# A change to a kernel

A Trainium2 kernel in raw Bass. Each change is traced through the code before it is run; then its result is given, and at the end why.

## The kernel

This version passes the check below. Parts that the changes do not touch are left out, as marked.

~~~python
from contextlib import ExitStack
import numpy as np
import concourse.bass as bass
from concourse import mybir
ALU = mybir.AluOpType
ACT = mybir.ActivationFunctionType
AX = mybir.AxisListType
F32, F16, BF16, I32 = mybir.dt.float32, mybir.dt.float16, mybir.dt.bfloat16, mybir.dt.int32
P = 128
WSCALE = 1024.0
KBOOST = 32.0
EPS = 1e-5
# ... lines 13 to 15 left out
class Signal:
    def __init__(self, sem, name, per):
        self.sem, self.name, self.per, self.seen = sem, name, per, {}
    def up(self, I, n=1):
        self.seen[I.id] = self.seen.get(I.id, 0) + n
        return self.sem, n
    def at(self, I, n):
# ... lines 23 to 33 stand in the diff
class PsumPlan:
    def __init__(self, pools, sections, tiles_of, outer, slow):
        slots = [s for p in pools.values() for s in p]
        self.tile, fills, frees = {}, dict.fromkeys(slots, 0), dict.fromkeys(slots, 0)
        self.per_loop = {}
        for sec in sections:
            turn = {p: {s: n - len(slots_) for n, s in enumerate(slots_)} for p, slots_ in pools.items()}
            now = 0
            open_until = dict.fromkeys(slots, -1)
            last_step = {(step[1].id, key): n for n, step in enumerate(sec.steps["PE"]) for key, _, _ in tiles_of(step)}
            f0, e0 = dict(fills), dict(frees)
            for n, step in enumerate(sec.steps["PE"]):
                for key, pool, n_free in tiles_of(step):
                    if n_free is None:
                        s = self.tile[(sec.name, step[1].id) + key][0]
                    else:
                        s = min((s for s in turn[pool] if open_until[s] <= n), key=turn[pool].get)
                        open_until[s] = last_step[(step[1].id, key)]
                    turn[pool][s] = now = now + 1
                    if key[0] in slow:
                        turn[pool][s] += slow[key[0]]
                    if n_free is None:
                        continue
                    self.tile[(sec.name, step[1].id) + key] = (s, fills[s], frees[s], n_free)
                    fills[s] += 1
                    frees[s] += n_free
            rounds = sec.loop[1] - sec.loop[0] if sec.loop else 1
            self.per_loop[sec.name] = {s: (fills[s] - f0[s], frees[s] - e0[s]) for s in slots}
            for s in slots:
                fills[s] = f0[s] + rounds * (fills[s] - f0[s])
                frees[s] = e0[s] + rounds * (frees[s] - e0[s])
        self.per_outer = {s: (fills[s], frees[s]) for s in slots}
ENGINES = ("PE", "ACT", "DVE", "POOL", "SP")
def woven(order, **streams):
    found = {}
    for engine in ENGINES:
        found[engine] = []
        for word in (order if isinstance(order, str) else order[engine]).split():
            stream, step = word.split(".")
            kind, *r = step.split(",")
            if stream in streams:
                found[engine].append((kind, streams[stream], *[int(v) for v in r]))
    return found
def joined(*parts):
    return {engine: [step for part in parts for step in part[engine]] for engine in ENGINES}
class Phase:
    def __init__(self, nc, ctx, name, counts, pools, sections, tiles_of, outer=1, slow={}):
        self.nc, self.ctx, self.name, self.counts = nc, ctx, name, counts
        self.sections, self.outer = sections, outer
        self.plan = PsumPlan(pools, sections, tiles_of, outer, slow)
        self.signals = {}
        slots = [s for p in pools.values() for s in p]
        self.full = {s: ctx.enter_context(nc.semaphore(f"{name}_full_{s}")) for s in slots}
        self.free = {s: ctx.enter_context(nc.semaphore(f"{name}_free_{s}")) for s in slots}
    def new_signal(self, name):
        s = Signal(self.ctx.enter_context(self.nc.semaphore(f"{self.name}_{name}")), name,
                   self.counts.get((self.name, name), 1))
        self.signals[name] = s
        return s
    def start_credits(self, eng):
        for s in list(self.signals.values()):
            eng.sem_inc(s.sem, 1)
        for s in list(self.full.values()) + list(self.free.values()):
            eng.sem_inc(s, 1)
    def measured(self):
        out = {}
        for n, s in self.signals.items():
            seen = set(s.seen.values())
            assert len(seen) == 1, (n, s.seen)
            out[(self.name, n)] = seen.pop()
        return out
# ... lines 105 to 109 left out
class Walk:
    def __init__(self, phase, eng, name, batches_per_outer=0):
        self.ph, self.eng, self.name, self.bpo = phase, eng, name, batches_per_outer
    def run(self, steps, layer=None):
        for sec in self.ph.sections:
            if sec.loop:
                with self.eng.Fori(sec.loop[0], sec.loop[1]) as i:
                    self.body(sec, steps, i, layer)
            else:
                self.body(sec, steps, None, layer)
    def body(self, sec, steps, i, layer):
        self.sec, self.i, self.layer = sec, i, layer
        for step in sec.steps[self.name]:
            kind, I, *args = step
# ... lines 124 to 130 stand in the diff
            steps[kind](I, *args)
    def _count(self, s, base, which):
        v = base
# ... lines 134 to 138 left out
    def is_full(self, *key):
        s, fills, _, _ = self.ph.plan.tile[(self.sec.name, self.I.id) + key]
        return At((self.ph.full[s], self._count(s, fills, 0) + 2), fills)
    def is_free(self, *key):
        s, _, frees, _ = self.ph.plan.tile[(self.sec.name, self.I.id) + key]
        return At((self.ph.free[s], self._count(s, frees, 1) + 1), frees)
    def is_drained(self, *key):
        s, _, frees, n_free = self.ph.plan.tile[(self.sec.name, self.I.id) + key]
# ... lines 147 to 162 left out
    for _ in range(3):
# ... lines 164 to 179 left out
    base = ((idx + f32(0.4 * Dh)) / f32(1.4 * Dh)).astype(np.float64)
    power = ((t - T // 2) / f32(window // 2)).astype(np.float64)
    scale = base[None, :] ** power[:, None]
    scale = np.concatenate([scale, scale], -1)
# ... lines 184 to 197 left out
def full_attention_phase(nc, counts, x, w_qkv, w_out, out, attn_res):
    B, T, D = x.shape
    NT, NC = T // P, D // P
    H = 16
    DH = D // H
# ... lines 203 to 207 left out
    HB = DH // 2
    KR = 3 * DH
    S = P // 2
    cos, sin = rope_tables(T, DH)
    cos_d = nc.inline_tensor(cos, name="rope_cos").ap()
    sin_d = nc.inline_tensor(sin, name="rope_sin").ap()
    last = B - 1
    order = {
        "PE": """T.M2,3,0,0 B.M1,0,0 B.M1,0,1 T.M2,3,0,1 T.M2,3,1,0 T.M2,3,1,1 T.MV,3,0,0 T.MV,3,0,1 B.M1,1,0 T.MV,3,1,0 T.MV,3,1,1
               T.M2,3,2,0 B.M1,1,1 B.M1,2,0 T.M2,3,2,1 B.M1,2,1 T.MV,3,2,0 T.MV,3,2,1 T.M2,3,3,0 T.M2,3,3,1 B.M1,3,0 T.MV,3,3,0
               B.M1,3,1 B.M1,4,0 A.XT B.M1,4,1 B.MM,0 T.MV,3,3,1 T.MO,3 B.M1,5,0 B.M1,5,1 A.PQ,0 T.MT A.PQ,1 B.M1,6,0 T.MP B.M2,0,0,0
               B.M2,0,0,1 B.M1,6,1 B.MV,0,0,0 B.MV,0,0,1 B.M2,0,1,0 B.M1,7,0 B.M2,0,1,1 B.M1,7,1 B.M2,0,2,0 B.M2,0,2,1 B.MV,0,1,0
               B.MV,0,1,1 B.M1,8,0 B.M2,0,3,0 B.M1,8,1 B.MM,1 B.M1,9,0 A.PV B.M1,9,1 B.M2,0,3,1 B.MV,0,2,0 B.MV,0,2,1 B.M1,10,0
# ... lines 221 to 239 left out
    def a(name, par, add, first=False):
        return Inst(name, par, add, first)
    sections = [
        Section("start", woven(order, A=a("A_0", 0, lambda i: 0, True))),
        Section("first", joined(woven(order, B=a("B_0", 0, lambda i: 0), A=a("A_1", 1, lambda i: 1)),
                                woven(order, B=a("B_1", 1, lambda i: 1), T=a("T_0", 0, lambda i: 0), A=a("A_2", 0, lambda i: 2)))),
        Section("pairs", joined(woven(order, B=a("B_even", 0, lambda i: i * 2), T=a("T_odd", 1, lambda i: i * 2 - 1),
                                      A=a("A_odd", 1, lambda i: i * 2 + 1)),
# ... lines 248 to 254 left out
    pools = {"pair": ["p0", "p1", "p2"], "acc": ["o0", "o1"]}
# ... lines 256 to 269 left out
    with ExitStack() as ctx:
        def sb(name, shape, dt):
            return ctx.enter_context(nc.sbuf_tensor("m_" + name, shape, dt))
        ph = Phase(nc, ctx, "m", counts, pools, sections, tiles_of)
        psum = {s: ctx.enter_context(nc.psum_tensor("m_" + s, [P, 1024], F32)) for s in pools["pair"]}
        psum |= {s: ctx.enter_context(nc.psum_tensor("m_" + s, [P, 512], F32)) for s in pools["acc"]}
        wq_h, wq_l = sb("wq_h", [P, NC, 3 * D], F16), sb("wq_l", [P, NC, 3 * D], F16)
        wo_h, wo_l = sb("wo_h", [P, NC, D], F16), sb("wo_l", [P, NC, D], F16)
        cos_t, sin_t = sb("cos", [P, T], F32), sb("sin", [P, 2, T], F32)
# ... lines 279 to 286 left out
        hi, lo = [[sb(f"{n}{r}", [P, 2, T], F16) for r in range(2)] for n in ("hi", "lo")]
        QT, KT = [[sb(f"{n}{p}", [P, NP2, T], F16) for p in range(2)] for n in ("QT", "KT")]
# ... lines 289 to 291 left out
        OT = [sb(f"OT{r}", [P, T], F32) for r in range(2)]
# ... lines 293 to 304 left out
        hi_ready, lo_ready, stacked = ph.new_signal("hi_ready"), ph.new_signal("lo_ready"), ph.new_signal("stacked")
# ... lines 306 to 309 left out
        w_hi, const_done = [ctx.enter_context(nc.semaphore("m_" + n)) for n in ("w_hi", "const_done")]
        sp_held = ctx.enter_context(nc.semaphore("m_sp_held"))
        ones_done = ctx.enter_context(nc.semaphore("m_ones_done"))
        w_lo, ident_done = [ctx.enter_context(nc.semaphore("m_" + n)) for n in ("w_lo", "ident_done")]
# ... lines 314 to 499 left out
                dve.tensor_tensor(xT_l[:].rearrange("p c t -> p (c t)"), psum[w.slot("XT")][:, :],
                                  xT_h[:].rearrange("p c t -> p (c t)"), ALU.subtract)\
# ... lines 502 to 615 left out
def layers_phase(nc, counts, wqkv, q_scale, k_scale, wo, ln_g, ln_b, w1, b1, w2, b2, out, attn_res):
    B, T, D = out.shape
    L = wqkv.shape[0]
    NT, NC = T // P, D // P
    W = P
    INNER = wo.shape[1]
    H = 8
    DH = INNER // H
    NP_ = H // 2
    HID = w2.shape[1]
    NF = -(-HID // P)
    TAIL = HID - (NF - 1) * P
    NK = 2 * (NT - 1) * W + W
    G32 = 32
    HALF = P // 2
# ... lines 631 to 639 stand in the diff
               C.OT,0 C.PV,3 N.XH C.OT,1 C.WO,0 C.WO,1 C.WO,2 C.WO,3""",
        "ACT": """C.V,0 C.V,1 C.V,2 C.V,3 A.XT C.ST,0 A.QK,0 C.ST,1 A.QK,1 C.ST,2 A.QK,2 C.ST,3 A.QK,3 F.W1,0 F.W1,1 F.H1,0 F.W1,2
               F.H1,1 F.W1,3 F.H1,2 F.W1,4 F.H1,3 F.W1,5 C.LM F.H1,4 F.H1,5 A.HI,0 C.L2,0 C.L2,1 C.L2,2 C.L2,3 C.OT,0 A.HI,1 N.XH
               C.OT,1 A.HI,2 A.HI,3""",
        "DVE": """A.XT A.QK,0 A.QK,1 A.QK,2 A.QK,3 F.W1,0 F.W1,1 C.L1,0 C.L1,1 F.W1,2 C.L1,2 C.L1,3 C.LM A.RN F.W1,3 F.W1,4 F.W1,5
               F.W2,0 N.LN F.W2,1 F.W2,2 A.SH,0 C.PV,0 C.PV,1 C.PV,2 C.OT,0 C.PV,3 N.XH C.OT,1 C.WO,0 C.WO,1 C.WO,2 C.WO,3 A.SH,1
               A.SH,2 N.ZB A.SH,3""",
        "POOL": """A.QK,0 A.QK,1 A.QK,2 A.QK,3 F.H1,0 F.H1,1 F.H1,2 A.NM,0 F.H1,3 F.H1,4 F.H1,5 A.SQ,0 C.L2,0 C.L2,1 A.NM,1 C.L2,2 C.L2,3
# ... lines 648 to 671 stand in the diff
            "ST": lambda: [(("STa", *r), "pair", 1), (("STb", *r), "pair", 1)],
            "L1": lambda: [(("L1", 2 * r[0] + e), "pair", 1) for e in range(2)],
            "LM": lambda: [(("LM",), "pair", 1)],
# ... lines 675 to 679 left out
            "W1": lambda: [(("W1", *r), "pair", 1)],
            "W2": lambda: [(("W2",), "pair", 1 if r[0] == 0 else None)],
        }.get(kind, lambda: [])()
# ... lines 683 to 689 stand in the diff
        w1_h, w1_l = sb("w1_h", [P, NC, 2 * HID], F16), sb("w1_l", [P, NC, 2 * HID], F16)
        w2_h, w2_l = sb("w2_h", [P, NF, D], F16), sb("w2_l", [P, NF, D], F16)
# ... lines 692 to 703 stand in the diff
        klt = [sb(f"klt{t}", [P, INNER], F16) for t in range(NT)]
        qkt = sb("qkt", [P, 2 * H + NP_, T], F16)
        QT, KH, KL = qkt[:, 0:H], qkt[:, H:2 * H], qkt[:, 2 * H:]
        vl = sb("vl", [P, NT, H, DH + 1], F32)
        negm, negm4, mT = sb("negm", [P, NT, H], BF16), sb("negm4", [P, NT, P // G32, G32], BF16), sb("mT", [P, T], BF16)
        Pall = sb("Pl", [P, 4, NK], F32)
        Pl = [Pall[:, r, :] for r in range(4)]
        rden, on = sb("rden", [P, NP_, 2, NT], F32), sb("on", [P, NT, INNER], F32)
        oT_h, oT_l = sb("oT_h", [P, NP_, T], F16), sb("oT_l", [P, NP_, T], F16)
        x1, x1s, xb = sb("x1", [P, NT, D], F32), sb("x1s", [P, NT, D // 2], F32), sb("xb", [P, NT, D], F32)
        stats, mv = sb("stats", [P, NT, 2, 6], F32), sb("mv", [P, NT, 2], F32)
# ... lines 715 to 733 stand in the diff
        negm_ready = S("negm_ready")
        rn_ready, vl_ready = S("rn_ready"), S("vl_ready")
        x1_ready, shifted, ar_loaded, xb_ready, z_ready = S("x1_ready"), S("shifted"), S("ar_loaded"), S("xb_ready"), S("z_ready")
        ln_link, xh_ready, xhT_h_ready = S("ln_link"), S("xh_ready"), S("xhT_h_ready")
        g_ready, hh_ready, hl_ready, y_stored = S("g_ready"), S("hh_ready"), S("hl_ready"), S("y_stored")
        q_lo_ready, hs_ready, masked = S("q_lo_ready"), S("hs_ready"), S("masked")
        xT_ready, xhT_ready, xr_loaded = S("xT_ready"), S("xhT_ready"), S("xr_loaded")
        sp_held = ctx.enter_context(nc.semaphore("f_sp_held"))
        const_done, mask_zero, mask_done = [ctx.enter_context(nc.semaphore("f_" + n)) for n in ("const_done", "mask_zero", "mask_done")]
# ... lines 743 to 745 left out
        block = ctx.enter_context(nc.Block())
        def q_hi(r):
# ... lines 748 to 769 stand in the diff
                        for c in range(NC):
# ... lines 771 to 778 stand in the diff
                for c in range(NC):
                    for t in range(NT):
# ... lines 781 to 783 left out
            def xt(I):
                to_columns("XT", xs, x_loaded.at(I, 16))
            def qk(I, t):
                pe.wait_ge(*xT_ready.at(I, 1))
                pe.wait_ge(*w.is_free("QK", t))
# ... lines 789 to 814 left out
                tiles = [psum[w.slot("L1", 2 * hp + e)] for e in range(2)]
# ... lines 816 to 894 left out
            def w1_(I, f):
                pe.wait_ge(*xhT_ready.at(I, 1))
                pe.wait_ge(*w.is_free("W1", f))
# ... lines 898 to 902 left out
                mm.then_inc(*w.fills("W1", f))
            def w2_(I, part):
                if part == 0:
                    pe.wait_ge(*w.is_free("W2"))
                pe.wait_ge(*hl_ready.at(I, NF * (part + 1) // 3))
# ... lines 908 to 932 stand in the diff
                act.activation(xT_h[:, :, 1:T + 1], psum[w.slot("XT")][:, :].rearrange("p (c t) -> p c t", c=NC), ACT.Copy)\
                    .then_inc(*xT_h_ready.up(I))
            def qk(I, t):
                act.wait_ge(*w.is_full("QK", t))
                if t > 0:
                    act.wait_ge(*ss_ready.at(I, t))
                act.activation(sq[:], psum[w.slot("QK", t)][:, :], ACT.Square).then_inc(*sq_ready.up(I))
            def v_(I, t):
                act.wait_ge(*w.is_full("V", t))
                act.activation(vl[:, t, :, 0:DH], psum[w.slot("V", t)][:, 0:INNER].rearrange("p (h d) -> p h d", h=H), ACT.Copy,
                               scale=1 / WSCALE).then_inc(*w.frees("V", t))
                if t == NT - 1:
                    act.wait_ge(*w.is_drained("V", t))
                    act.activation(mark_a[:], mark_a[:], ACT.Copy).then_inc(*vl_ready.up(I))
# ... lines 947 to 971 left out
            def ot(I, half):
                act.wait_ge(*w.is_full("OT", half))
                act.activation(oT_h[:, 2 * half:2 * half + 2, :].rearrange("p c t -> p (c t)"), psum[w.slot("OT", half)][:, :], ACT.Copy)\
                    .then_inc(*oT_h_ready.up(I))
            def xh_(I):
                act.wait_ge(*w.is_full("XH"))
                act.activation(xhT_h[:].rearrange("p c t -> p (c t)"), psum[w.slot("XH")][:, :], ACT.Copy).then_inc(*xhT_h_ready.up(I))
            def w1_(I, f):
                n = rows(f)
                act.wait_ge(*w.is_full("W1", f))
                act.activation(G[f % 2][0:n, :], psum[w.slot("W1", f)][0:n, T:2 * T], ACT.Gelu, bias=bias[0:n, 1, f:f + 1],
                               scale=1 / WSCALE).then_inc(*g_ready.up(I))
            def h1(I, f):
                n = rows(f)
                act.wait_ge(*w.is_drained("W1", f))
# ... lines 987 to 998 stand in the diff
            dve.memset(x1s[:].rearrange("p t d -> p (t d)"), 0.0).then_inc(const_done, 1)
            for m in (xT_h, xT_l):
                dve.memset(m[:, :, 0:2], 0.0)
            for m in (hT_h, hT_l, w2_h, w2_l):
                dve.memset(m[:, NF - 1, :], 0.0)
            dve.memset(mark_a[:], 0.0)
# ... lines 1005 to 1030 stand in the diff
                dve.tensor_tensor(bias[0:TAIL, :, NF - 1], wb[0:TAIL, :, NF - 1], b1_t[0:TAIL, :, NF - 1], ALU.add)\
# ... lines 1032 to 1044 stand in the diff
                                  xT_h[:, :, 1:T + 1], ALU.subtract).then_inc(*w.frees("XT"))
                dve.memset(mark_x[:], 0.0).then_inc(*xT_ready.up(I))
            def qk(I, t):
                ps = psum[w.slot("QK", t)]
                dve.wait_ge(*sq_ready.at(I, t + 1))
                dve.tensor_reduce(ss[:, t, :], sq[:].rearrange("p (h d) -> p h d", d=DH), AX.X, ALU.add).then_inc(*ss_ready.up(I))
                if t == 0:
                    dve.wait_ge(*q_lo_ready.before(I, 1))
# ... lines 1053 to 1082 left out
                    dve.tensor_reduce(negm[:, :, h], psum[w.slot("L1", h)][:, :].rearrange("p (n k) -> p n k", n=NT),
                                      AX.X, ALU.max, negate=True).then_inc(*w.frees("L1", h))
# ... lines 1085 to 1095 left out
            def ot(I, half):
                dve.wait_ge(*oT_h_ready.at(I, half + 1))
                dve.tensor_tensor(oT_l[:, 2 * half:2 * half + 2, :].rearrange("p c t -> p (c t)"), psum[w.slot("OT", half)][:, :],
                                  oT_h[:, 2 * half:2 * half + 2, :].rearrange("p c t -> p (c t)"), ALU.subtract)\
                    .then_inc(*w.frees("OT", half))
            def wo_(I, c):
                if c < NP_ - 1:
                    return
                dve.wait_ge(*w.is_full("WO"))
                dve.wait_ge(*xr_loaded.at(I, 16))
                dve.wait_ge(*shifted.before(I, 1))
                dve.wait_ge(*xb_ready.before(I, 1))
                dve.scalar_tensor_tensor(x1[:].rearrange("p t d -> p (t d)"), psum[w.slot("WO")][:, :], 1 / WSCALE,
# ... lines 1109 to 1123 stand in the diff
                    ins = dve.bn_stats(stats[:, t, 1, :], x1s[:, t, :])
                link(ins)
                dve.memset(mark_v[:], 0.0)
                for t in range(NT):
                    ins = dve.bn_aggr(mv[:, t, :], stats[:, t].rearrange("p a s -> p (a s)"))
# ... lines 1129 to 1131 left out
                for t in range(NT):
                    for i, src in enumerate((x1[:, t, 0:D // 2], x1s[:, t, :])):
                        ins = dve.tensor_scalar(xh[:, t, i * (D // 2):(i + 1) * (D // 2)], src, mv[:, t, 0:1], rstd[:, t:t + 1],
                                                ALU.subtract, ALU.mult)
                ins.then_inc(*xh_ready.up(I))
            def xh_(I):
                dve.wait_ge(*xhT_h_ready.at(I, 1))
                dve.tensor_tensor(xhT_l[:].rearrange("p c t -> p (c t)"), psum[w.slot("XH")][:, :],
                                  xhT_h[:].rearrange("p c t -> p (c t)"), ALU.subtract).then_inc(*w.frees("XH"))
                dve.memset(mark_h[:], 0.0).then_inc(*xhT_ready.up(I))
            def w1_(I, f):
# ... lines 1143 to 1146 left out
                dve.scalar_tensor_tensor(hp_[f % 2][0:n, :], psum[w.slot("W1", f)][0:n, 0:T], bias[0:n, 0, f:f + 1],
                                         G[f % 2][0:n, :], ALU.add, ALU.mult).then_inc(*w.frees("W1", f))
            def w2_(I, part):
# ... lines 1150 to 1164 stand in the diff
            pool.wait_ge(mask_zero, len(mats))
            for m in (ident, identb, identf):
                pool.affine_select(out=m[:], in_=m[:], compare_op=ALU.not_equal, fill=1.0, base=0,
# ... lines 1168 to 1187 left out
            def sq_(I, t):
                pool.wait_ge(*hi_ready.at(I, t + 1))
                pool.tensor_tensor(q_lo(t), u[t][:, 0:INNER].rearrange("p (c e d) -> p c e d", c=NP_, e=2),
                                   q_hi(t), ALU.subtract).then_inc(*q_lo_ready.up(I))
            def h1(I, f):
                n = rows(f)
                pool.wait_ge(*hs_ready.at(I, f + 1))
                pool.tensor_tensor(hT_l[0:n, f, :], hp_[f % 2][0:n, :], hT_h[0:n, f, :], ALU.subtract).then_inc(*hl_ready.up(I))
            def l2(I, hp):
                for h in (2 * hp, 2 * hp + 1):
                    pool.wait_ge(*w.is_drained("L2", h))
                    pool.tensor_tensor(mark_l[:, h:h + 1], mark_p[:], mark_p[:], ALU.add)
                    own = Pl[h % 4][:].rearrange("p (j k) -> p j k", k=W)[:, 0:2 * NT - 1:2, :]
                    nxt = Pl[h % 4][:].rearrange("p (j k) -> p j k", k=W)[:, 1:2 * NT - 1:2, :]
                    pool.affine_select(out=own, in_=own, compare_op=ALU.is_ge, fill=0.0, base=0,
                                       pattern=[[0, NT], [1, W]], channel_multiplier=-1).then_inc(*masked.up(I))
# ... lines 1204 to 1248 stand in the diff
                sp.dma_start(xr[:], out_v[I.local]).then_inc(*xr_loaded.up(I, 16))
            def lx(I):
                hold(x1_ready.at(I, 1))
                hold(xh_ready.before(I, 1))
# ... lines 1253 to 1258 stand in the diff
                if part < 2:
# ... lines 1260 to 1267 stand in the diff
    return ph.measured()
def program(nc, counts, x, w_qkv, w_out, wqkv, q_scale, k_scale, wo, ln_g, ln_b, w1, b1, w2, b2, out):
    attn_res = nc.dram_tensor("attn_res", x.shape, F32, kind="Internal").ap()
# ... lines 1271 to 1275 left out
def _head_halves(n, heads=16):
    at = np.arange(n).reshape(3, -1)
    of = at[:2].reshape(2, heads // 2, 2, 2, -1).transpose(0, 3, 2, 4, 1)
# ... lines 1279 to 1290 left out
    _, counts = build({})
    nc, _ = build(counts)
    r = run_bass_kernel_spmd(nc, [{"in_" + n: arrays[n] for n in _INS}], core_ids=[0])
    return r.results[0]["out"]
~~~

## The check

Each version is built for the chip and then run in the instruction-level simulator with its race detector on. The run must end, and the outputs must be finite and agree with the reference within bounds. A version can fail by a data race, a semaphore race, a deadlock, NaN or inf, wrong values, a read of memory that it has not written, or a refusal by the build. The simulator fills memory that was never written with NaN and refuses most reads of bytes that still belong to an earlier tile.

## Change 1, to the kernel above

~~~diff
--- before.py
+++ after.py
@@ -23,11 +23,13 @@
         return self.sem, I.b * self.per + (n + 1)
     def now(self, I):
         return self.at(I, self.seen[I.id])
+    def local(self, I, n):
+        return self.sem, I.local * self.per + (n + 1)
     def before(self, I, k):
         return self.sem, (I.b - (k - 1)) * self.per + 1
 class Inst:
-    def __init__(self, id, par, add, first=False):
-        self.id, self.par, self.add, self.first, self.b = id, par, add, first, None
+    def __init__(self, id, par, add, first=False, base=0):
+        self.id, self.par, self.add, self.first, self.base, self.b = id, par, add, first, base, None
 class Section:
     def __init__(self, name, steps, loop=None):
         self.name, self.steps, self.loop = name, steps, loop
@@ -124,7 +126,7 @@
             if kind not in steps:
                 continue
             I.b = I.add(i)
-            I.local = I.b
+            I.local = I.b - I.base if I.base else I.b
             if layer is not None:
                 I.b = I.b + layer * self.bpo
             self.I = I
@@ -631,9 +633,6 @@
     base_cos, base_sin = xpos_tables(T, DH, W, 8.0)
     cos_d = nc.inline_tensor(base_cos, name="xpos_cos").ap()
     sin_d = nc.inline_tensor(base_sin, name="xpos_sin").ap()
-    last_only = np.zeros((L, 1), np.float32)
-    last_only[L - 1] = 1.0
-    last_only_d = nc.inline_tensor(last_only, name="last_only").ap()
     order = {
         "PE": """C.V,0 C.V,1 C.V,2 C.V,3 A.XT C.ST,0 A.QK,0 C.ST,1 A.QK,1 C.ST,2 A.QK,2 C.ST,3 A.QK,3 F.W1,0 F.W1,1 C.L1,0 C.L1,1
                F.W1,2 C.L1,2 C.L1,3 F.W1,3 F.W1,4 F.W1,5 C.LM F.W2,0 C.L2,0 F.W2,1 F.W2,2 C.L2,1 C.PV,0 C.L2,2 C.L2,3 C.PV,1 C.PV,2
@@ -648,24 +647,52 @@
                N.LS A.SQ,1 A.NM,2 A.SQ,2 A.NM,3 A.SQ,3""",
         "SP": """F.W2,0 A.XT N.LX F.W2,1 F.W2,2 C.XR N.XH""",
     }
-    a = lambda n, add: Inst(n, 0, add)
-    prep = a("prep", lambda i: 0)
-    sections = [
-        Section("weights", {engine: [("WB", prep)] for engine in ENGINES}),
-        Section("first", woven(order, A=a("A_first", lambda i: 0))),
-        Section("second", woven(order, A=a("A_second", lambda i: 1), C=a("C_second", lambda i: 0))),
-        Section("third", woven(order, A=a("A_third", lambda i: 2), C=a("C_third", lambda i: 1), N=a("N_third", lambda i: 0))),
-        Section("rounds", woven(order, A=a("A", lambda i: i), C=a("C", lambda i: i - 1), N=a("N", lambda i: i - 2),
-                                F=a("F", lambda i: i - 3)), loop=(3, B)),
-        Section("last", joined(woven(order, C=a("C_last", lambda i: B - 1), N=a("N_late", lambda i: B - 2), F=a("F_later", lambda i: B - 3)),
-                               woven(order, N=a("N_last", lambda i: B - 1), F=a("F_late", lambda i: B - 2)),
-                               woven(order, F=a("F_last", lambda i: B - 1)))),
-    ]
+    def of(name, layer, add):
+        return Inst(f"{name}{layer}", 0, add, base=layer * B)
+    def weave(name, **late):
+        at, layer = name
+        return woven(order, **{x: of(f"{x}_{at}_", (layer if n >= 0 else layer - 1), (lambda i, n=n: layer * B + n)) for x, n in late.items()})
+    def with_steps(steps, engine, where, *new):
+        old = steps[engine]
+        at = {"start": 0, "end": len(old)}.get(where)
+        if at is None:
+            at = 1 + [step[0] for step in old].index(where)
+        steps[engine] = old[:at] + list(new) + old[at:]
+    K = [Inst(f"K{layer}", 0, (lambda i, layer=layer: layer)) for layer in range(L)]
+    sections = [Section("queries", {engine: [("WQ", K[0])] for engine in ENGINES})]
+    for layer in range(L):
+        more = layer > 0
+        r0 = weave(("first", layer), A=0, **(dict(C=-1) if False else {}), **(dict(N=-1, F=-2) if more else {}))
+        r1 = weave(("second", layer), A=1, C=0, **(dict(F=-1) if more else {}))
+        r2 = weave(("third", layer), A=2, C=1, N=0)
+        if not more:
+            for engine in ("ACT", "DVE"):
+                with_steps(r0, engine, "start", ("WO_", K[0]))
+        with_steps(r0, "PE", "end", ("WO_", K[layer]))
+        with_steps(r1, "SP", "end", ("WE", K[layer]))
+        with_steps(r2, "SP", "start", ("WF", K[layer]))
+        for engine in ("PE", "ACT", "DVE"):
+            with_steps(r2, engine, "LM", ("WF", K[layer]))
+        with_steps(r2, "PE", "end", ("WR", K[layer]))
+        sections += [Section(f"first{layer}", r0), Section(f"second{layer}", r1), Section(f"third{layer}", r2)]
+        v = layer * B
+        sections.append(Section(f"rounds{layer}", woven(order, A=of("A", layer, lambda i: i), C=of("C", layer, lambda i: i - 1),
+                                                        N=of("N", layer, lambda i: i - 2), F=of("F", layer, lambda i: i - 3)),
+                                loop=(v + 3, v + B)))
+        tail = weave(("tail", layer), C=B - 1, N=B - 2, F=B - 3)
+        if layer < L - 1:
+            with_steps(tail, "SP", "start", ("WQ", K[layer + 1]))
+            for engine in ("ACT", "DVE"):
+                with_steps(tail, engine, "LM", ("WQ", K[layer + 1]))
+                with_steps(tail, engine, "end", ("WO_", K[layer + 1]))
+            with_steps(tail, "PE", "end", ("WQ", K[layer + 1]))
+        sections.append(Section(f"tail{layer}", tail))
+    sections += [Section("late", weave(("late", L - 1), N=B - 1, F=B - 2)), Section("last", weave(("last", L - 1), F=B - 1))]
     pools = {"pair": ["p0", "p1", "p2", "p3"]}
     def tiles_of(step):
         kind, I, *r = step
         return {
-            "WB": lambda: [(("WB",), "pair", 1)],
+            "WF": lambda: [(("WB",), "pair", 1)],
             "XT": lambda: [(("XT",), "pair", 1)],
             "QK": lambda: [(("QK", *r), "pair", 1)],
             "V": lambda: [(("V", *r), "pair", 1)],
@@ -683,7 +710,7 @@
     with ExitStack() as ctx:
         def sb(name, shape, dt):
             return ctx.enter_context(nc.sbuf_tensor("f_" + name, shape, dt))
-        ph = Phase(nc, ctx, "f", counts, pools, sections, tiles_of, outer=L, slow={"QK": 2.5})
+        ph = Phase(nc, ctx, "f", counts, pools, sections, tiles_of, slow={"QK": 2.5})
         psum = {s: ctx.enter_context(nc.psum_tensor("f_" + s, [P, 1024], F32)) for s in pools["pair"]}
         wq_h, wq_l = sb("wq_h", [P, NC, 3 * INNER], F16), sb("wq_l", [P, NC, 3 * INNER], F16)
         wo_h, wo_l = sb("wo_h", [P, NP_, D], F16), sb("wo_l", [P, NP_, D], F16)
@@ -692,12 +719,12 @@
         cos_t, sin_t = sb("cos", [P, NT, 2, DH], F32), sb("sin", [P, NT, 2, DH], F32)
         qk_scale, lng, lnb = sb("qk_scale", [P, 2, DH], F32), sb("lng", [P, NC], F32), sb("lnb", [P, NC], F32)
         b1_t, bias, b2_t = sb("b1", [P, 2, NF], F32), sb("bias", [P, 2, NF], F32), sb("b2", [P, D], F32)
-        is_last = sb("is_last", [P, 1], F32)
         ident, identb, identf = sb("ident", [P, P], F16), sb("identb", [P, P], BF16), sb("identf", [P, P], F32)
         masks, mask0, sel = sb("masks", [P, 2, P], BF16), sb("mask0", [P, 2, P], BF16), sb("sel", [P, H, P], BF16)
         xs = sb("xs", [P, NT, D], F32)
         xT_h, xT_l = sb("xT_h", [P, NC, T + 2], F16), sb("xT_l", [P, NC, T + 2], F16)
-        u = [sb(f"u{t}", [P, 2 * INNER], F32) for t in range(NT)]
+        U = sb("u", [P, NT, 2 * INNER], F32)
+        u = [U[:, t, :] for t in range(NT)]
         bt, sq = sb("bt", [P, 2 * INNER], F32), sb("sq", [P, 2 * INNER], F32)
         ss, rn, rt = [sb(n, [P, NT, 2 * H], F32) for n in ("ss", "rn", "rt")]
         qst, khh = [[sb(f"{n}{t}", [P, H, 2 * DH], F16) for t in range(NT)] for n in ("qst", "khh")]
@@ -715,19 +742,22 @@
         var, rstd, tmp = sb("var", [P, NT], F32), sb("rstd", [P, NT], F32), sb("tmp", [P, NT], F32)
         xh = sb("xh", [P, NT, D], F32)
         xhT_h, xhT_l = sb("xhT_h", [P, NC, T], F16), sb("xhT_l", [P, NC, T], F16)
-        G, hp_ = [[sb(f"{n}{r}", [P, T], F32) for r in range(2)] for n in ("G", "hp")]
-        hT_h, hT_l = sb("hT_h", [P, NF, T], F16), sb("hT_l", [P, NF, T], F16)
+        gates, hT = sb("gates", [P, 4, T], F32), sb("hT", [P, 2, NF, T], F16)
+        G, hp_ = [[gates[:, 2 * n + r, :] for r in range(2)] for n in range(2)]
+        hT_h, hT_l = hT[:, 0], hT[:, 1]
         ar, xr = xh, sb("xr", [P, NT, D], F32)
         mark_v, mark_p = sb("mark_v", [1, 1], F32), sb("mark_p", [1, 1], F32)
         mark_l, mark_a = sb("mark_l", [1, H], F32), sb("mark_a", [1, 1], F32)
         mark_x, mark_h = sb("mark_x", [1, 1], F32), sb("mark_h", [1, 1], F32)
-        st_q = qkt[:].rearrange("p h t -> p (h t)").bitcast(F32)[:, 0:NC * 3 * INNER].rearrange("p (c n) -> p c n", c=NC)
-        st_1 = Pall[:].rearrange("p r k -> p (r k)")[:, 0:NC * 2 * HID].rearrange("p (c n) -> p c n", c=NC)
-        st_2 = hT_h[:].rearrange("p f t -> p (f t)").bitcast(F32).rearrange("p (f n) -> p f n", f=NF)
-        st_o = u[0][:].rearrange("p (f n) -> p f n", f=NP_)
+        st_q = U[:, 0:NT - 1, :].rearrange("p t n -> p (t n)").rearrange("p (c n) -> p c n", c=NC)
+        st_o = u[NT - 1].rearrange("p (f n) -> p f n", f=NP_)
+        st_1 = hT[:].rearrange("p a f t -> p (a f t)").bitcast(F32)[:, 0:NC * 2 * HID].rearrange("p (c n) -> p c n", c=NC)
+        st_2 = gates[:].rearrange("p a t -> p (a t)")[:, 0:NF * D].rearrange("p (f n) -> p f n", f=NF)
         S = ph.new_signal
         wq_loaded, w1_loaded, wo_loaded, tables_loaded = S("wq_loaded"), S("w1_loaded"), S("wo_loaded"), S("tables_loaded")
-        w_hi, w_lo, w1_scaled, tables_done = S("w_hi"), S("w_lo"), S("w1_scaled"), S("tables_done")
+        w_hi, w_lo, w1_scaled = S("w_hi"), S("w_lo"), S("w1_scaled")
+        tables_done = S("tables_done")
+        w2_loaded, b2_loaded = S("w2_loaded"), S("b2_loaded")
         x_loaded, xT_h_ready, sq_ready, rn_link = S("x_loaded"), S("xT_h_ready"), S("sq_ready"), S("rn_link")
         bt_used, u_ready, hi_ready, ss_ready, stack_ready = S("bt_used"), S("u_ready"), S("hi_ready"), S("ss_ready"), S("stack_ready")
         rden_ready, oT_h_ready = S("rden_ready"), S("oT_h_ready")
@@ -748,22 +778,27 @@
             return qst[r][:].rearrange("p h (s d) -> p (h s) d", s=2).rearrange("p (c x) d -> p c x d", x=4)[:, :, 0::3, :]
         def q_lo(r):
             return qst[r][:].rearrange("p h (s d) -> p (h s) d", s=2).rearrange("p (c x) d -> p c x d", x=4)[:, :, 1:3, :]
-        def layer_inst(layer):
+        def all_of_layer(layer):
             I = Inst("layer", 0, None)
-            I.b = layer
+            I.b = layer * B
             return I
+        def weights_of(I):
+            return K[I.base // B]
         def rows(f):
             return P if f < NF - 1 else TAIL
         def hidden(g, f):
             return slice(g * HID + f * P, g * HID + f * P + rows(f))
         @block.tensor
         def _(pe):
-            w = Walk(ph, pe, "PE", B)
+            w = Walk(ph, pe, "PE")
             pe.wait_ge(const_done, N_CONST)
             pe.wait_ge(mask_done, N_MASK)
-            def weight_bias(I):
-                K = layer_inst(w.layer)
-                pe.wait_ge(*w1_loaded.at(K, w1_loaded.per))
+            def wq(I):
+                pe.wait_ge(*w_lo.at(I, 1))
+            def wo_weights(I):
+                pe.wait_ge(*w_lo.at(I, 2))
+            def wf(I):
+                pe.wait_ge(*w1_loaded.at(I, w1_loaded.per))
                 pe.wait_ge(*w.is_free("WB"))
                 for g in range(2):
                     for f in range(NF):
@@ -771,8 +806,8 @@
                             mm = pe.matmul(psum[w.slot("WB")][0:rows(f), g * NF + f:g * NF + f + 1],
                                            st_1[:, c, hidden(g, f)], lnb[:, c:c + 1], start=(c == 0), stop=(c == NC - 1))
                 mm.then_inc(*w.fills("WB"))
-                pe.wait_ge(*w_lo.at(K, 4))
-                pe.wait_ge(*tables_done.at(K, 4))
+            def wr(I):
+                pe.wait_ge(*w_lo.at(I, 4))
             def to_columns(key, src, ready):
                 pe.wait_ge(*ready)
                 pe.wait_ge(*w.is_free(key))
@@ -908,25 +943,26 @@
                 mm = to_rows("W2", range(NT), range(NF * part // 3, NF * (part + 1) // 3), NF, (hT_h, hT_l), w2_h, w2_l)
                 if part == 2:
                     mm.then_inc(*w.fills("W2"))
-            with pe.Fori(0, L) as layer:
-                w.run({"WB": weight_bias, "XT": xt, "QK": qk, "V": v_, "ST": st, "L1": l1, "LM": lm, "L2": l2, "PV": pv,
-                       "OT": ot, "WO": wo_, "XH": xh_, "W1": w1_, "W2": w2_}, layer)
+            w.run({"WQ": wq, "WO_": wo_weights, "WF": wf, "WR": wr, "XT": xt, "QK": qk, "V": v_, "ST": st, "L1": l1, "LM": lm, "L2": l2,
+                   "PV": pv, "OT": ot, "WO": wo_, "XH": xh_, "W1": w1_, "W2": w2_})
         @block.scalar
         def _(act):
-            w = Walk(ph, act, "ACT", B)
+            w = Walk(ph, act, "ACT")
             act.wait_ge(const_done, N_CONST)
-            def weight_hi(I):
-                K = layer_inst(w.layer)
-                act.wait_ge(*wq_loaded.at(K, wq_loaded.per))
-                act.activation(wq_h[:], st_q, ACT.Copy, scale=WSCALE).then_inc(*w_hi.up(K))
-                act.wait_ge(*wo_loaded.at(K, wo_loaded.per))
-                act.activation(wo_h[:], st_o, ACT.Copy, scale=WSCALE).then_inc(*w_hi.up(K))
+            def wq(I):
+                act.wait_ge(*wq_loaded.at(I, wq_loaded.per))
+                act.activation(wq_h[:], st_q, ACT.Copy, scale=WSCALE).then_inc(*w_hi.up(I))
+            def wo_weights(I):
+                act.wait_ge(*wo_loaded.at(I, wo_loaded.per))
+                if I.b > 0:
+                    act.wait_ge(*x1_ready.at(all_of_layer(I.b), 0))
+                act.activation(wo_h[:], st_o, ACT.Copy, scale=WSCALE).then_inc(*w_hi.up(I))
+            def wf(I):
+                act.wait_ge(*w2_loaded.at(I, w2_loaded.per))
                 act.activation(w2_h[:, 0:NF - 1, :], st_2[:, 0:NF - 1, :], ACT.Copy, scale=WSCALE)
-                act.activation(w2_h[0:TAIL, NF - 1, :], st_2[0:TAIL, NF - 1, :], ACT.Copy, scale=WSCALE).then_inc(*w_hi.up(K))
-                act.wait_ge(*w1_scaled.at(K, NC))
-                act.activation(w1_h[:], st_1, ACT.Copy).then_inc(*w_hi.up(K))
-                act.wait_ge(*w_lo.at(K, 4))
-                act.wait_ge(*tables_done.at(K, 4))
+                act.activation(w2_h[0:TAIL, NF - 1, :], st_2[0:TAIL, NF - 1, :], ACT.Copy, scale=WSCALE).then_inc(*w_hi.up(I))
+                act.wait_ge(*w1_scaled.at(I, NC))
+                act.activation(w1_h[:], st_1, ACT.Copy).then_inc(*w_hi.up(I))
             def xt(I):
                 act.wait_ge(*vl_ready.before(I, 1))
                 act.wait_ge(*w.is_full("XT"))
@@ -987,12 +1023,11 @@
                 act.activation(hT_h[0:n, f, :], hp_[f % 2][0:n, :], ACT.Copy, scale=1 / WSCALE).then_inc(*hh_ready.up(I))
                 act.wait_ge(*hh_ready.now(I))
                 act.activation(hp_[f % 2][0:n, :], hp_[f % 2][0:n, :], ACT.Copy, scale=1 / WSCALE).then_inc(*hs_ready.up(I))
-            with act.Fori(0, L) as layer:
-                w.run({"WB": weight_hi, "XT": xt, "QK": qk, "V": v_, "HI": hi, "ST": st, "LM": lm, "L2": l2, "OT": ot,
-                       "XH": xh_, "W1": w1_, "H1": h1}, layer)
+            w.run({"WQ": wq, "WO_": wo_weights, "WF": wf, "XT": xt, "QK": qk, "V": v_, "HI": hi, "ST": st, "LM": lm, "L2": l2, "OT": ot,
+                   "XH": xh_, "W1": w1_, "H1": h1})
         @block.vector
         def _(dve):
-            w = Walk(ph, dve, "DVE", B)
+            w = Walk(ph, dve, "DVE")
             dve.memset(mT[:], 0.0).then_inc(const_done, 1)
             dve.memset(negm4[:].rearrange("p t g h -> p (t g h)"), 0.0).then_inc(const_done, 1)
             dve.memset(vl[:, :, :, DH:DH + 1].rearrange("p t h o -> p (t h) o"), 1.0).then_inc(const_done, 1)
@@ -1005,26 +1040,29 @@
             dve.memset(mark_v[:], 0.0).then_inc(const_done, 1)
             dve.wait_ge(const_done, N_CONST - 2)
             dve.memset(mark_v[:], 0.0).then_inc(const_done, 2)
-            def weights(I):
-                K = layer_inst(w.layer)
-                dve.wait_ge(*w_hi.at(K, 1))
-                dve.scalar_tensor_tensor(wq_l[:], st_q, WSCALE, wq_h[:], ALU.mult, ALU.subtract).then_inc(*w_lo.up(K))
-                dve.wait_ge(*w_hi.at(K, 2))
-                dve.scalar_tensor_tensor(wo_l[:], st_o, WSCALE, wo_h[:], ALU.mult, ALU.subtract).then_inc(*w_lo.up(K))
-                dve.wait_ge(*w_hi.at(K, 3))
+            def wq(I):
+                dve.wait_ge(*w_hi.at(I, 1))
+                dve.scalar_tensor_tensor(wq_l[:], st_q, WSCALE, wq_h[:], ALU.mult, ALU.subtract).then_inc(*w_lo.up(I))
+                dve.wait_ge(*tables_loaded.at(I, tables_loaded.per))
+                for i in range(2):
+                    dve.tensor_tensor(cos_t[:, :, i, :], cos_t[:, :, i, :],
+                                      qk_scale[:, i:i + 1, :].to_broadcast([P, NT, DH]), ALU.mult)
+                    ins = dve.tensor_tensor(sin_t[:, :, i, :].rearrange("p t (s d) -> p t s d", s=2),
+                                            sin_t[:, :, i, :].rearrange("p t (s d) -> p t s d", s=2),
+                                            qk_scale[:, i, :].rearrange("p (s d) -> p s d", s=2)[:, ::-1, :].unsqueeze(1)
+                                            .to_broadcast([P, NT, 2, DH // 2]), ALU.mult)
+                ins.then_inc(*tables_done.up(I))
+                dve.wait_ge(*tables_done.now(I))
+            def wo_weights(I):
+                dve.wait_ge(*w_hi.at(I, 2))
+                dve.scalar_tensor_tensor(wo_l[:], st_o, WSCALE, wo_h[:], ALU.mult, ALU.subtract).then_inc(*w_lo.up(I))
+            def wf(I):
+                dve.wait_ge(*w_hi.at(I, 3))
                 dve.scalar_tensor_tensor(w2_l[:, 0:NF - 1, :], st_2[:, 0:NF - 1, :], WSCALE, w2_h[:, 0:NF - 1, :],
                                          ALU.mult, ALU.subtract)
                 dve.scalar_tensor_tensor(w2_l[0:TAIL, NF - 1, :], st_2[0:TAIL, NF - 1, :], WSCALE, w2_h[0:TAIL, NF - 1, :],
-                                         ALU.mult, ALU.subtract).then_inc(*w_lo.up(K))
-                dve.wait_ge(*tables_loaded.at(K, tables_loaded.per))
-                for i in range(2):
-                    dve.tensor_tensor(cos_t[:, :, i, :], cos_t[:, :, i, :],
-                                      qk_scale[:, i:i + 1, :].to_broadcast([P, NT, DH]), ALU.mult).then_inc(*tables_done.up(K))
-                    dve.tensor_tensor(sin_t[:, :, i, :].rearrange("p t (s d) -> p t s d", s=2),
-                                      sin_t[:, :, i, :].rearrange("p t (s d) -> p t s d", s=2),
-                                      qk_scale[:, i, :].rearrange("p (s d) -> p s d", s=2)[:, ::-1, :].unsqueeze(1)
-                                      .to_broadcast([P, NT, 2, DH // 2]), ALU.mult).then_inc(*tables_done.up(K))
-                dve.wait_ge(*w1_loaded.at(K, w1_loaded.per))
+                                         ALU.mult, ALU.subtract).then_inc(*w_lo.up(I))
+                dve.wait_ge(*w1_loaded.at(I, w1_loaded.per))
                 dve.wait_ge(*w.is_full("WB"))
                 wb = psum[w.slot("WB")][:, 0:2 * NF].rearrange("p (g f) -> p g f", g=2)
                 dve.tensor_tensor(bias[:, :, 0:NF - 1], wb[:, :, 0:NF - 1], b1_t[:, :, 0:NF - 1], ALU.add)
@@ -1032,13 +1070,14 @@
                     .then_inc(*w.frees("WB"))
                 for c in range(NC):
                     dve.tensor_scalar(st_1[:, c, :], st_1[:, c, :], lng[:, c:c + 1], WSCALE, ALU.mult, ALU.mult)\
-                        .then_inc(*w1_scaled.up(K))
-                dve.wait_ge(*w1_scaled.at(K, NC))
+                        .then_inc(*w1_scaled.up(I))
+                dve.wait_ge(*w1_scaled.at(I, NC))
                 dve.tensor_scalar(bias[:, 0, 0:NF - 1], bias[:, 0, 0:NF - 1], WSCALE, None, ALU.mult)
                 dve.tensor_scalar(bias[0:TAIL, 0, NF - 1:NF], bias[0:TAIL, 0, NF - 1:NF], WSCALE, None, ALU.mult)
-                dve.wait_ge(*w_hi.at(K, 4))
-                dve.tensor_tensor(w1_l[:], st_1, w1_h[:], ALU.subtract).then_inc(*w_lo.up(K))
-                dve.wait_ge(*w_lo.at(K, 4))
+                dve.wait_ge(*w_hi.at(I, 4))
+                dve.tensor_tensor(w1_l[:], st_1, w1_h[:], ALU.subtract).then_inc(*w_lo.up(I))
+                dve.wait_ge(*w_lo.at(I, 4))
+                dve.memset(hT_h[:, NF - 1, :], 0.0)
             def xt(I):
                 dve.wait_ge(*xT_h_ready.at(I, 1))
                 dve.tensor_tensor(xT_l[:, :, 1:T + 1], psum[w.slot("XT")][:, :].rearrange("p (c t) -> p c t", c=NC),
@@ -1109,15 +1148,18 @@
                                          xr[:].rearrange("p t d -> p (t d)"), ALU.mult, ALU.add).then_inc(*w.frees("WO"))
                 dve.memset(mark_v[:], 0.0).then_inc(*x1_ready.up(I))
             def zb(I):
+                if I.base < (L - 1) * B:
+                    return
                 dve.wait_ge(*xb_ready.at(I, 1))
-                dve.wait_ge(*ar_loaded.at(I, 16))
-                dve.scalar_tensor_tensor(xb[:].rearrange("p t d -> p (t d)"), ar[:].rearrange("p t d -> p (t d)"), is_last[:, 0:1],
-                                         xb[:].rearrange("p t d -> p (t d)"), ALU.mult, ALU.add).then_inc(*z_ready.up(I))
+                dve.wait_ge(*ar_loaded.local(I, 16))
+                dve.tensor_tensor(xb[:].rearrange("p t d -> p (t d)"), ar[:].rearrange("p t d -> p (t d)"),
+                                  xb[:].rearrange("p t d -> p (t d)"), ALU.add).then_inc(*z_ready.up(I))
             def ln(I):
                 def link(ins):
                     ins.then_inc(*ln_link.up(I))
                     dve.wait_ge(*ln_link.now(I))
-                dve.wait_ge(*z_ready.before(I, 1))
+                if I.base == (L - 1) * B:
+                    dve.wait_ge(*z_ready.local(I, 0))
                 dve.wait_ge(*shifted.at(I, 32))
                 for t in range(NT):
                     dve.bn_stats(stats[:, t, 0, :], x1[:, t, 0:D // 2])
@@ -1150,15 +1192,17 @@
                 if part < 2:
                     return
                 dve.wait_ge(*w.is_full("W2"))
-                dve.wait_ge(*z_ready.at(I, 1))
+                if I.base == (L - 1) * B:
+                    dve.wait_ge(*z_ready.local(I, 1))
+                else:
+                    dve.wait_ge(*xb_ready.at(I, 1))
                 dve.scalar_tensor_tensor(xb[:].rearrange("p t d -> p (t d)"), psum[w.slot("W2")][:, :], 1 / WSCALE,
                                          xb[:].rearrange("p t d -> p (t d)"), ALU.mult, ALU.add).then_inc(*w.frees("W2"))
-            with dve.Fori(0, L) as layer:
-                w.run({"WB": weights, "XT": xt, "QK": qk, "RN": rn_, "SH": sh, "L1": l1, "LM": lm, "PV": pv, "OT": ot, "WO": wo_,
-                       "LN": ln, "ZB": zb, "XH": xh_, "W1": w1_, "W2": w2_}, layer)
+            w.run({"WQ": wq, "WO_": wo_weights, "WF": wf, "XT": xt, "QK": qk, "RN": rn_, "SH": sh, "L1": l1, "LM": lm, "PV": pv, "OT": ot,
+                   "WO": wo_, "LN": ln, "ZB": zb, "XH": xh_, "W1": w1_, "W2": w2_})
         @block.gpsimd
         def _(pool):
-            w = Walk(ph, pool, "POOL", B)
+            w = Walk(ph, pool, "POOL")
             mats = (ident, identb, identf, sel, masks, mask0)
             for m in mats:
                 pool.memset(m[:], 0.0).then_inc(mask_zero, 1)
@@ -1204,45 +1248,51 @@
                     pool.affine_select(out=nxt, in_=nxt, compare_op=ALU.is_ge, fill=0.0, base=0,
                                        pattern=[[0, NT - 1], [-1, W]], channel_multiplier=1).then_inc(*masked.up(I))
             def ls(I):
+                pool.wait_ge(*b2_loaded.at(weights_of(I), 16))
                 pool.wait_ge(*x1_ready.at(I, 1))
                 pool.wait_ge(*y_stored.at(I, 0))
                 pool.tensor_tensor(xb[:], x1[:], b2_t[:].unsqueeze(1).to_broadcast([P, NT, D]), ALU.add).then_inc(*xb_ready.up(I))
-            with pool.Fori(0, L) as layer:
-                w.run({"QK": qk, "NM": nm, "SQ": sq_, "H1": h1, "L2": l2, "LS": ls}, layer)
+            w.run({"QK": qk, "NM": nm, "SQ": sq_, "H1": h1, "L2": l2, "LS": ls})
         @block.sync
         def _(sp):
             hold = lambda at: stop(sp, at, sp_held)
-            w = Walk(ph, sp, "SP", B)
+            w = Walk(ph, sp, "SP")
             ph.start_credits(sp)
-            def weights(I):
-                K = layer_inst(w.layer)
-                layer = w.layer
-                done = Inst("layer_before", 0, None)
-                done.b = layer * B
-                hold(y_stored.at(done, 0))
+            def load(I, done, dst, src):
+                sp.dma_start(dst, src, allow_slow_non_contiguous=True).then_inc(*done.up(I, 16))
+            def wq(I):
+                layer = I.b
+                if layer > 0:
+                    hold(hi_ready.at(all_of_layer(layer), 0))
+                    hold(q_lo_ready.at(all_of_layer(layer), 0))
+                    hold(stack_ready.at(all_of_layer(layer), 0))
                 sp.wait_ge(const_done, N_CONST)
-                def load(done, dst, src):
-                    sp.dma_start(dst, src, allow_slow_non_contiguous=True).then_inc(*done.up(K, 16))
-                load(wq_loaded, st_q, wqkv[layer].rearrange("(c p) n -> p c n", p=P))
+                load(I, wq_loaded, st_q, wqkv[layer].rearrange("(c p) n -> p c n", p=P))
+                load(I, tables_loaded, cos_t[:], cos_d.rearrange("(t p) i d -> p t i d", p=P))
+                load(I, tables_loaded, sin_t[:], sin_d.rearrange("(t p) i d -> p t i d", p=P))
+                load(I, tables_loaded, qk_scale[:, 0, :], q_scale[layer].partition_broadcast(P))
+                load(I, tables_loaded, qk_scale[:, 1, :], k_scale[layer].partition_broadcast(P))
+                load(I, wo_loaded, st_o, wo[layer].rearrange("(c p) n -> p c n", p=P))
+            def we(I):
+                hold(xb_ready.at(all_of_layer(I.b), 0))
+                load(I, b2_loaded, b2_t[:], b2[I.b].partition_broadcast(P))
+            def wf(I):
+                layer = I.b
+                hold(y_stored.at(all_of_layer(layer), 0))
                 for c in range(NC):
-                    load(w1_loaded, st_1[:, c, :], w1[layer][c * P:(c + 1) * P, :])
-                load(w1_loaded, lnb[:], ln_b[layer].rearrange("(c p) -> p c", p=P))
-                load(w1_loaded, lng[:], ln_g[layer].rearrange("(c p) -> p c", p=P))
+                    load(I, w1_loaded, st_1[:, c, :], w1[layer][c * P:(c + 1) * P, :])
+                load(I, w1_loaded, lnb[:], ln_b[layer].rearrange("(c p) -> p c", p=P))
+                load(I, w1_loaded, lng[:], ln_g[layer].rearrange("(c p) -> p c", p=P))
                 for g in range(2):
-                    load(w1_loaded, b1_t[:, g, 0:NF - 1], b1[layer][g * HID:g * HID + (NF - 1) * P].rearrange("(f p) -> p f", p=P))
-                    load(w1_loaded, b1_t[0:TAIL, g, NF - 1:NF],
+                    load(I, w1_loaded, b1_t[:, g, 0:NF - 1], b1[layer][g * HID:g * HID + (NF - 1) * P].rearrange("(f p) -> p f", p=P))
+                    load(I, w1_loaded, b1_t[0:TAIL, g, NF - 1:NF],
                          b1[layer][g * HID + (NF - 1) * P:(g + 1) * HID].rearrange("(p o) -> p o", o=1))
-                load(wo_loaded, st_o, wo[layer].rearrange("(c p) n -> p c n", p=P))
-                load(wo_loaded, st_2[:, 0:NF - 1, :], w2[layer][0:(NF - 1) * P, :].rearrange("(f p) n -> p f n", p=P))
-                load(wo_loaded, st_2[0:TAIL, NF - 1, :], w2[layer][(NF - 1) * P:HID, :])
-                load(tables_loaded, cos_t[:], cos_d.rearrange("(t p) i d -> p t i d", p=P))
-                load(tables_loaded, sin_t[:], sin_d.rearrange("(t p) i d -> p t i d", p=P))
-                load(tables_loaded, qk_scale[:, 0, :], q_scale[layer].partition_broadcast(P))
-                load(tables_loaded, qk_scale[:, 1, :], k_scale[layer].partition_broadcast(P))
-                load(tables_loaded, b2_t[:], b2[layer].partition_broadcast(P))
-                load(tables_loaded, is_last[:], last_only_d[layer].partition_broadcast(P))
+                load(I, w2_loaded, st_2[:, 0:NF - 1, :], w2[layer][0:(NF - 1) * P, :].rearrange("(f p) n -> p f n", p=P))
+                load(I, w2_loaded, st_2[0:TAIL, NF - 1, :], w2[layer][(NF - 1) * P:HID, :])
             def xt(I):
                 hold(xT_ready.before(I, 1))
+                if I.base:
+                    hold(y_stored.before(I, B))
                 sp.dma_start(xs[:], out_v[I.local]).then_inc(*x_loaded.up(I, 16))
             def xr_(I):
                 hold(x1_ready.before(I, 1))
@@ -1253,6 +1303,8 @@
                 sp.dma_start(x1s[1:P, :, :], x1[0:P - 1, :, D // 2:D]).then_inc(*shifted.up(I, 16))
                 sp.dma_start(x1s[0:1, 1:NT, :], x1[P - 1:P, 0:NT - 1, D // 2:D]).then_inc(*shifted.up(I, 16))
             def xh_(I):
+                if I.base < (L - 1) * B:
+                    return
                 hold(xhT_ready.at(I, 1))
                 sp.dma_start(ar[:], res_v[I.local]).then_inc(*ar_loaded.up(I, 16))
             def w2_(I, part):
@@ -1260,8 +1312,7 @@
                     return
                 hold(w.is_drained("W2"))
                 sp.dma_start(out_v[I.local], xb[:]).then_inc(*y_stored.up(I, 16))
-            with sp.Fori(0, L) as layer:
-                w.run({"WB": weights, "XT": xt, "XR": xr_, "LX": lx, "XH": xh_, "W2": w2_}, layer)
+            w.run({"WQ": wq, "WE": we, "WF": wf, "XT": xt, "XR": xr_, "LX": lx, "XH": xh_, "W2": w2_})
             end = Inst("after", 0, None)
             end.b = L * B
             hold(y_stored.at(end, 0))
~~~

### Trace

1. Hunks in order.
- `Signal.local`, `Inst.base`, and `I.local = I.b - I.base`: indices only.
- `last_only` and `is_last` removed.
- One loop over layers becomes Python-unrolled sections that overlap adjacent layers; weights move into steps WQ, WO_, WF, WE and WR.
- `WB` tile key moves to step WF; `outer=L` dropped.
- `u`, `G`/`hp_` and `hT_*` become views of `U`, `gates` and `hT`; `st_q`, `st_o`, `st_1`, `st_2` alias them.
- New `w2_loaded`, `b2_loaded`; `tables_done` rises once.
- PE, ACT, DVE and SP weight steps rewritten; `zb`, `ln`, `w2_` and SP `xh_` conditional on the last layer; `ls` waits for b2; `xt` waits for `y_stored`.

2. Index arithmetic. For layer 1, `weave(("first",1))` gives A b=B, base B, local 0. N=-1 has b=B-1 and base 0, local B-1; F=-2 has local B-2. In "second", F=-1 has local B-1. "rounds1" runs i from B+3 to 2B-1 with F=i-3 starting at b=B, local 0. The tail holds C=2B-1, N=2B-2, F=2B-3. Every stream meets each image once, in order, so `I.b * per` values continue across layers.

3. Does a shared `K` object spoil counts? `K[l].add` returns l and base is 0. `seen` is keyed by "K0", "K1". Per layer `w_hi` gets 1+1+2=4, `w_lo` 1+1+2=4, `tables_done` 1, `w1_scaled` NC, the same for each id. POOL runs no K step, so its `weights_of(I)` reads a `b` set by earlier walks, and that value is the plain integer layer. `b2_loaded.at(K[0],16)` = 17 is reached by the load. `z_ready` is raised only by last-layer ids, each once, so `measured()` sees one value.

4. View sizes. The old `NC*3*INNER` must fit `(NT-1)*2*INNER`; with NC=2, NT=4 both are 3*1024=3072 at INNER=512. `st_o` is 4*256=1024, equal to `u[3]`. With NF=6 (the W1 steps run 0..5), `st_2` takes 1536 of 2048 floats. `hT` gives 6*512=3072 floats for `4*HID`, and NF=6 caps HID at 768, so it fits. These shapes follow from the orders and equal halves; space barely changes.

5. Does staging damage the padded rows of `hT`? If HID is near 682, `st_1` ends at float 2728, while `hT_l[:, 5]` starts at 1536+1280=2816, so its zeros stay. `hT_h[:, 5]` occupies 1280..1535 and is overwritten. The diff adds `dve.memset(hT_h[:, NF - 1, :], 0.0)` after waiting for `w_lo` 4. ACT's later h1 write for f=5 waits `is_drained("W1", 5)`, raised by a later DVE instruction. The exact HID is not printed; a finite value in padding would meet zeroed w2 rows.

6. Staging into U for layer 1. SP holds `hi_ready`, `q_lo_ready` and `stack_ready` at B images. ACT reads `st_q` after `wq_loaded`, DVE after `w_hi` 1. DVE's next write of `u` comes after `wq_l` and `wo_l`, which waited `w_hi` 1 and 2, so ACT's reads are over. The `hi` and `sh` bodies are left out, so their reads of `u` are covered only as far as these three signals show. SP waits before it issues the DMA; the Trainium skill's page DMA: Bandwidth & Descriptors says that any semaphore wait happens on the issuing sequencer before dispatch.

7. Could that hold deadlock? If `stack_ready` comes from C.ST in the tail, SP blocks until PE and ACT reach it. C.V and C.ST come before any step needing an SP product of the tail; xhT for F was made in the previous round. It resolves.

8. Overwriting `wq_h`. ACT's WQ in the tail follows its C.V steps, each waiting `is_full("V")`, so PE's last reads have ended; `wq_l` follows through `w_hi`. PE waits `w_lo` 1 at tail end before A.QK of layer 1. Closed.

9. `wo_h`: ACT waits `x1_ready` at layer*B, i.e. B+1 with the credit, for layer 1. DVE reaches C.WO before its own WO_ step at the end, and C.WO needs SP's XR but no later ACT step. PE's WO_ wait stands at the end of "first", before C=0. Closed, no cycle.

10. WF. Layer 0 holds for `y_stored` 1, the credit. Layer 1 holds for 16B+1; the store of F=-1 was issued by SP in "second1". G, hp and hT are then idle. Order: PE WB reads `st_1`, fills; DVE waits full, scales; ACT waits `w1_scaled` and writes `w1_h`; DVE waits `w_hi` 4. PE's WR waits `w_lo` 4 before F.W1. ACT overwrites G only after a W1 fill, which is after WR, so DVE has read `st_2`. Closed.

11. WB slot. It is filled after PE's LM and drained by DVE's WF, also just after LM. ACT's WF is likewise after LM. No engine waits here on a step behind it. `_count` is partly left out; `is_full` and `is_free` use the section name and `K` id, which the plan stores too.

12. Tables. PE and ACT lose the `tables_done` wait, but DVE waits `tables_done.now`. POOL cannot read PSUM, so its QK input comes from DVE after that wait; its body is left out. At reload, consumers finished behind `hi_ready` and `q_lo_ready`.

13. `xh` reuse without z. For non-last layers DVE ln rewrites `xh`; the previous DVE XH waited `xhT_h_ready`, which follows PE's full signal. For the last layer `z_ready.local(I,0)` = local+1 covers the `ar` load. `w2_` waits `xb_ready` elsewhere. Closed.

14. DRAM and b2. XT for b=B waits `y_stored` 17, the store of image 0. Stores are serial because LS waits `y_stored.at(I,0)`, so no two in-flight DMAs can fill one count. WE holds `xb_ready` at B images; N=-1 LS ran in "first1", and N=0 LS in "third1" waits 33. Closed.

15. No fault is found. The riskiest access is the DMA into U for the next layer during the tail, closed by the three holds of `wq`; the residual doubt is in left-out bodies and `_count`. The forecast is a pass.

Verdict before the run: it passes the check (chance of passing: 76 in 100).

### Result

The version deadlocked.

~~~text
DeadlockException: Deadlock detected!
simulate(): machine quiescent with 34 timeline(s) still parked — deadlock:
  core 0 I-11894: parked on SemWait { wait: SyncWait { sync_type: semaphore, id: 145, ant_name: Some("f_free_p3"), wait_mode: sem_ge_imm, wait_value: Some(169), wait_reg: None }, receive_overhead_ns: 8 }
  core 0 I-13308: parked on SemWait { wait: SyncWait { sync_type: semaphore, id: 150, ant_name: Some("f_w_hi"), wait_mode: sem_ge_imm, wait_value: Some(6), wait_reg: None }, receive_overhead_ns: 7 }
[cut]
~~~

## Trying a fix

The second parked wait, `f_w_hi` at 6, is `w_hi.at(K[1],1)` = 1*4+1+1: DVE's WQ in `tail0`. The first is on `f_free_p3` at 169; the other waits are cut. The change puts WQ after `LM` on both engines, but their orders differ there. ACT runs F.H1,3 before C.LM, and h1 waits for `is_drained("W1", 3)`, which needs DVE's F.W1,3. DVE runs F.W1,3 only after C.LM, now behind WQ, which needs ACT's WQ after C.LM: a cycle. A repair must let DVE finish F.W1,3 to F.W1,5 first. Placing its WQ after F.W2,0 does that. WF is sound: "third" weaves no F.

~~~diff
--- before.py
+++ after.py
@@ -684,5 +684,5 @@
             with_steps(tail, "SP", "start", ("WQ", K[layer + 1]))
             for engine in ("ACT", "DVE"):
-                with_steps(tail, engine, "LM", ("WQ", K[layer + 1]))
+                with_steps(tail, engine, {"ACT": "LM", "DVE": "W2"}[engine], ("WQ", K[layer + 1]))
                 with_steps(tail, engine, "end", ("WO_", K[layer + 1]))
             with_steps(tail, "PE", "end", ("WQ", K[layer + 1]))
~~~

DVE now drains all W1 tiles before it waits for `w_hi` 6, so ACT passes F.H1,3 and C.LM and raises it. F.W2,0 does nothing on DVE, and PE waits for `w_lo` only at the end of the tail. No count or space changes. The risk is a second fault in the code of layer 1 that the deadlock hid, such as a race on the staging in `U`, `gates` or `hT`, where left-out bodies matter. Chance of passing: 77 in 100.

The patched version passed the check.

The run confirms that moving DVE's `WQ` behind F.W2,0 ends the deadlock, and it shows no second fault in the layer 1 code; the patched version was not run on a chip. The patch cures the fault and adds no wait. It gives up the position of DVE's `WQ` before F.W1,3 to F.W1,5. Directly after F.W1,5 would do as well, since F.W2,0 is empty on DVE. The try's "must" asked for too much: ACT's F.H1,4 and F.H1,5 stand behind C.LM, so by the printed orders this cycle needs only F.W1,3 ahead of DVE's wait. Placing ACT's `WQ` before F.H1,3 but behind C.ST,3 would break it too. Where `stack_ready` rises stands in left-out lines.

## Why change 1 failed

The rule comes from the code: each engine's stream runs in program order, so a wait may stand only where the engine that signals can reach its signal without anything, directly or through another engine, that the waiting engine does behind the wait. Before the change the weight steps stood alone in the section "weights", where no W1 drain that ACT needed could lie behind DVE's wait. A chip would be harmed too: the Trainium skill's page Debugging Trainium Hangs lists unsatisfiable semaphore waits as a cause of hangs.

The trace in hindsight. Step 7 asked about deadlock in the tail but tested only SP's holds, then wrote "It resolves". Step 8 followed ACT's `WQ` for overwrite safety and noted that `wq_l` follows "through `w_hi`", yet never asked whether ACT can reach that increment while DVE waits for it. It was assumed without checking that "after `LM`" means the same point on both engines.

Step 11 made the right kind of check for `WF`, and its statement holds there. It was not repeated for `WQ` in the tail, where `F=B-3` is present. Laying the two printed order strings side by side would have shown the difference.

Step 15's forecast of a pass was wrong, and its residual doubt about left-out bodies pointed away from the printed lines that decide the case. The patched version changes only one printed line.

To carry over. When a step with cross-engine waits is inserted after a named step in separate per-engine orders, write out each engine's order around it in every section that receives it. Check that the engine which must signal needs nothing, up to that signal, that the waiting engine does after its wait. What it needs after the signal does no harm.
